# A change to a kernel

A Trainium2 kernel in Tile for eight cores. Each change is traced through the code before it is run; then its result is given, and at the end why.

## The reference

~~~python
import numpy as np
import jax
import jax.numpy as jnp
def _softmax(x, axis=-1):
    return jax.nn.softmax(x, axis=axis)
def _gelu(x):
    return jax.nn.gelu(x, approximate=True)
def _silu(x):
    return jax.nn.silu(x)
def _sigmoid(x):
    return jax.nn.sigmoid(x)
def _layernorm(x, axis=-1, eps=1e-5):
    m = jnp.mean(x, axis=axis, keepdims=True)
    v = jnp.var(x, axis=axis, keepdims=True)
    return (x - m) / jnp.sqrt(v + eps)
def _scatter_add(tgt, idx, src, axis=0):
    return tgt.at[idx].add(src)
def _segment_sum(src, seg, n):
    return jax.ops.segment_sum(src, seg, n)
kernel_name = 'mk_conv_seq_d1_conv_nchw512_d5b107'
def setup_float32(seed: int = 0):
    np.random.seed(seed)
    _w = jnp.asarray
    def _rec_inputs():
        import jax
        import jax.numpy as jnp
        _gk = jax.random.key(0)
        x = 7.22e-05 + 1 * jax.random.normal(jax.random.fold_in(_gk, 1), (16, 512, 32, 32), jnp.float32)
        return x
    x = _rec_inputs()
    def _L0_conv_setup():
        import jax, jax.numpy as jnp
        import numpy as np
        NUM_HEADS = 8
        NUM_GROUPS = 32
        EPS = 1e-05
        def group_norm(x, scale, bias):
            b, c, t = x.shape
            xg = x.reshape(b, NUM_GROUPS, c // NUM_GROUPS, t)
            mean = xg.mean(axis=(2, 3), keepdims=True)
            var = xg.var(axis=(2, 3), keepdims=True)
            xn = ((xg - mean) * jax.lax.rsqrt(var + EPS)).reshape(b, c, t)
            return xn * scale[None, :, None] + bias[None, :, None]
        key = jax.random.key(0)
        ks = jax.random.split(key, 3)
        b, c, h, w = (16, 512, 32, 32)
        x = jax.random.normal(ks[0], (b, c, h, w), dtype=jnp.float32)
        gn_scale = jnp.ones((c,), jnp.float32)
        gn_bias = jnp.zeros((c,), jnp.float32)
        w_qkv = jax.random.normal(ks[1], (3 * c, c), jnp.float32) * c ** (-0.5)
        b_qkv = jnp.zeros((3 * c,), jnp.float32)
        w_proj = jax.random.normal(ks[2], (c, c), jnp.float32) * c ** (-0.5)
        b_proj = jnp.zeros((c,), jnp.float32)
        return {'x': x, 'gn_scale': gn_scale, 'gn_bias': gn_bias, 'w_qkv': w_qkv, 'b_qkv': b_qkv, 'w_proj': w_proj, 'b_proj': b_proj}
    _L0_conv_all = _L0_conv_setup()
    _L0_conv_in = {k: v for k, v in _L0_conv_all.items() if k in ('gn_scale', 'gn_bias', 'w_qkv', 'b_qkv', 'w_proj', 'b_proj', )}
    del _L0_conv_all
    return {
        "x": x,
        "L0_conv_gn_scale": _L0_conv_in["gn_scale"],
        "L0_conv_gn_bias": _L0_conv_in["gn_bias"],
        "L0_conv_w_qkv": _L0_conv_in["w_qkv"],
        "L0_conv_b_qkv": _L0_conv_in["b_qkv"],
        "L0_conv_w_proj": _L0_conv_in["w_proj"],
        "L0_conv_b_proj": _L0_conv_in["b_proj"],
    }
def reference_float32(x, L0_conv_gn_scale, L0_conv_gn_bias, L0_conv_w_qkv, L0_conv_b_qkv, L0_conv_w_proj, L0_conv_b_proj):
    import jax
    import jax.numpy as jnp
    def _L0_conv_ref(x, gn_scale, gn_bias, w_qkv, b_qkv, w_proj, b_proj):
        import jax, jax.numpy as jnp
        import numpy as np
        NUM_HEADS = 8
        NUM_GROUPS = 32
        EPS = 1e-05
        def group_norm(x, scale, bias):
            b, c, t = x.shape
            xg = x.reshape(b, NUM_GROUPS, c // NUM_GROUPS, t)
            mean = xg.mean(axis=(2, 3), keepdims=True)
            var = xg.var(axis=(2, 3), keepdims=True)
            xn = ((xg - mean) * jax.lax.rsqrt(var + EPS)).reshape(b, c, t)
            return xn * scale[None, :, None] + bias[None, :, None]
        b, c, h, w = x.shape
        t = h * w
        xf = x.reshape(b, c, t)
        xn = group_norm(xf, gn_scale, gn_bias)
        qkv = jnp.einsum('oc,bct->bot', w_qkv, xn) + b_qkv[None, :, None]
        dh = c // NUM_HEADS
        qkv = qkv.reshape(b * NUM_HEADS, 3 * dh, t)
        q, k, v = jnp.split(qkv, 3, axis=1)
        scale = dh ** (-0.25)
        logits = jnp.einsum('bct,bcs->bts', q * scale, k * scale)
        weight = jax.nn.softmax(logits.astype(jnp.float32), axis=-1).astype(logits.dtype)
        attn = jnp.einsum('bts,bcs->bct', weight, v)
        attn = attn.reshape(b, c, t)
        out = jnp.einsum('oc,bct->bot', w_proj, attn) + b_proj[None, :, None]
        return (xf + out).reshape(b, c, h, w)
    def _gn(v, G=32, eps=1e-5):
        B_, C_, H_, W_ = v.shape
        g = v.reshape(B_, G, C_ // G, H_, W_)
        m = jnp.mean(g, axis=(2, 3, 4), keepdims=True)
        s = jnp.var(g, axis=(2, 3, 4), keepdims=True)
        return ((g - m) / jnp.sqrt(s + eps)).reshape(v.shape)
    def _ln_c(v, eps=1e-6):
        m = jnp.mean(v, axis=1, keepdims=True)
        s = jnp.var(v, axis=1, keepdims=True)
        return (v - m) / jnp.sqrt(s + eps)
    def _ln_t(v, eps=1e-5):
        m = jnp.mean(v, axis=-1, keepdims=True)
        s = jnp.var(v, axis=-1, keepdims=True)
        return (v - m) / jnp.sqrt(s + eps)
    def _to_tokens(v):
        B_, C_, H_, W_ = v.shape
        return v.reshape(B_, C_, H_ * W_).transpose(0, 2, 1)
    def _from_tokens(t, like):
        B_, C_, H_, W_ = like.shape
        return t.transpose(0, 2, 1).reshape(B_, C_, H_, W_)
    x = _L0_conv_ref(x, L0_conv_gn_scale, L0_conv_gn_bias, L0_conv_w_qkv, L0_conv_b_qkv, L0_conv_w_proj, L0_conv_b_proj)
    return x
_drawn_inputs = setup_float32
def setup_float32(seed=0):
    import zlib
    import numpy as np
    out = dict(_drawn_inputs(seed))
    spreads = {'L0_conv_gn_scale': (1.0, 0.545),
     'L0_conv_gn_bias': (0.0, 0.1),
     'L0_conv_b_qkv': (0.0, 0.1),
     'L0_conv_b_proj': (0.0, 0.1)}
    factors = {}
    for name, (base, spread) in spreads.items():
        noise = np.random.default_rng([zlib.crc32(name.encode()), seed]).standard_normal(out[name].shape)
        drawn = base * np.exp(spread * noise) if base else spread * noise
        out[name] = jnp.asarray(drawn.astype(out[name].dtype))
    for name, factor in factors.items():
        out[name] = (out[name] * factor).astype(out[name].dtype)
    return out
def setup_inputs():
    return {k: jnp.asarray(v).astype(jnp.bfloat16) for k, v in setup_float32(0).items()}
def reference(**inputs):
    out = reference_float32(**{k: v.astype(jnp.float32) for k, v in inputs.items()})
    return jax.tree.map(lambda v: v.astype(jnp.bfloat16), out)
~~~

## The kernel

This version passes the check below.

~~~python
import contextlib
import numpy as np
import concourse.bass as bass
from concourse import mybir
from concourse.masks import make_identity
from concourse.replica_groups import get_cc_xor_peer_info
BF = mybir.dt.bfloat16
F32 = mybir.dt.float32
ALU = mybir.AluOpType
ACT = mybir.ActivationFunctionType
ENG = mybir.EngineType
PSUM = bass.MemoryType.PSUM
NCORE = 8
IMG = 2
C = 512
T = 1024
CT = 4
NT = 8
NP = 4
EPS = 1e-5
ARMS = 512
ROUNDS = [(0, 0, 512, False), (0, 512, 512, False), (1, 0, 512, False), (1, 512, 256, True), (1, 768, 256, True)]
AHEAD = 12
LO, HI = slice(0, 64), slice(64, 128)
HALF = (LO, HI)
def input_shard_spec():
    return {"x": (("core_a", "core_b", "hbm"), None, None, None)}
def sync_dep():
    return mybir.DependencyInfo(mybir.DependencyClass.Sync, mybir.DependencyReason.DATA)
def kernel(tc, ins, outs):
    nc = tc.nc
    x = ins["x"].rearrange("b c h w -> b c (h w)")
    wqkv, wproj = ins["L0_conv_w_qkv"], ins["L0_conv_w_proj"]
    out = outs[0].rearrange("b c h w -> b c (h w)")
    grp = np.kron(np.eye(8, dtype=np.float32), np.full((16, 16), 1.0 / 16, np.float32))
    grp_d = nc.inline_tensor(grp, name="grp_c")
    recv = nc.dram_tensor("recv_buf", [NCORE, IMG, C, T], BF)
    with contextlib.ExitStack() as st:
        pool = lambda *a, **k: st.enter_context(tc.tile_pool(*a, **k))
        const = pool(name="const", bufs=1)
        raw = pool(name="raw", bufs=1)
        big = pool(name="big", bufs=1)
        work = pool(name="work", bufs=2)
        ppool = pool(name="pp", bufs=AHEAD + 2)
        opool = pool(name="op", bufs=1)
        ps_s = pool(name="ps_s", bufs=2, space=PSUM)
        ps_1 = pool(name="ps_1", bufs=1, space=PSUM)
        recv_sb = {r: opool.tile([128, NCORE - 1, CT, n], BF, name=f"recv_sb{r}")
                   for r, (_, _, n, sb) in enumerate(ROUNDS) if sb}
        cc = st.enter_context(tc.collective(
            replica_groups=[list(range(NCORE))],
            shared_outs=[recv[:, :, :, :]] + [t[:] for t in recv_sb.values()], sems=len(ROUNDS)))
        st.enter_context(tc.manual_schedule(engines={ENG.PE, ENG.Activation, ENG.DVE, ENG.Pool, ENG.SP}))
        def relay(before, after):
            nop = nc.gpsimd.nop()
            tc.add_manual_dep(nop.ins, before.ins.name, sync_dep(), reason="row tiles share a bank")
            tc.add_manual_dep(after.ins, nop.ins.name, sync_dep(), reason="row tiles share a bank")
        x_sb = [big.tile([128, CT, T], BF, name=f"x{i}") for i in range(IMG)]
        xn = [big.tile([128, CT, T], BF, tag=("late" if i == 0 else "xn1"), name=f"xn{i}") for i in range(IMG)]
        wq_raw = raw.tile([128, NP, 3, C], BF, name="wq_raw")
        wp_raw = raw.tile([128, CT, C], BF, name="wp_raw")
        ident_f = raw.tile([128, 128], F32, name="ident_f")
        warm = raw.tile([128, 512], BF, name="warm")
        grp_sb = const.tile([128, 128], F32, name="grp")
        gam = const.tile([128, CT], BF, name="gam")
        bet = const.tile([128, CT], BF, name="bet")
        bqk = const.tile([128, 2, NP], BF, name="bqk")
        bv = const.tile([128, 8, 64], BF, name="bv")
        bp = const.tile([128, CT], BF, name="bp")
        xv = [x[i].rearrange("(ct p) t -> p ct t", p=128) for i in range(IMG)]
        wv = wqkv.rearrange("(j two t d) c -> j two d t c", j=NP, two=2, t=3)
        bq_v = ins["L0_conv_b_qkv"].rearrange("(j two t d) -> two d t j", j=NP, two=2, t=3)
        def load_w(j, eng):
            for two in range(2):
                eng.dma_start(out=wq_raw[HALF[two], j], in_=wv[j, two])
        nc.vector.memset(warm[:], 0.0)
        for ct in range(CT):
            nc.sync.dma_start(out=x_sb[0][:, ct, :], in_=xv[0][:, ct, :])
        load_w(0, nc.sync)
        nc.sync.dma_start(out=grp_sb[:], in_=grp_d[:, :])
        load_w(1, nc.sync)
        make_identity(nc, ident_f[:])
        nc.gpsimd.dma_start(out=gam[:], in_=ins["L0_conv_gn_scale"].rearrange("(ct p) -> p ct", p=128))
        nc.gpsimd.dma_start(out=bet[:], in_=ins["L0_conv_gn_bias"].rearrange("(ct p) -> p ct", p=128))
        for two in range(2):
            for t in (1, 0):
                nc.gpsimd.dma_start(out=bqk[HALF[two], t, :], in_=bq_v[two, :, t])
        nc.gpsimd.dma_start(out=bv[:], in_=ins["L0_conv_b_qkv"].rearrange("(o h t d) -> t o h d", o=1, t=3, d=64)[2].to_broadcast([128, 8, 64]))
        load_w(2, nc.sync)
        nc.sync.dma_start(out=x_sb[1][:], in_=xv[1])
        load_w(3, nc.sync)
        nc.sync.dma_start(out=wp_raw[:], in_=wproj.rearrange("(ot p) c -> p ot c", p=128))
        nc.gpsimd.dma_start(out=bp[:], in_=ins["L0_conv_b_proj"].rearrange("(ct p) -> p ct", p=128))
        ident = const.tile([128, 128], BF, name="ident")
        nc.vector.tensor_copy(ident[:], ident_f[:])
        mhalf = const.tile([128, CT], F32, name="mhalf")
        nc.gpsimd.memset(mhalf[:], -0.5)
        wT = big.tile([128, CT, NP, 3, 128], BF, name="wT")
        wpT = big.tile([128, CT, C], BF, name="wpT")
        class Norm:
            def __init__(self, i):
                self.i = i
                self.st = work.tile([128, CT, 2, 6], F32, tag="st", name="st")
                self.mv = work.tile([128, CT, 2], F32, tag="mv", name="mv")
            def stats(self, ct, halves=(0, 1)):
                for hf in halves:
                    nc.vector.bn_stats(self.st[:, ct, hf, :], x_sb[self.i][:, ct, hf * 512:hf * 512 + 512])
            def moments(self, cts):
                for ct in cts:
                    nc.vector.bn_aggr(self.mv[:, ct, :], self.st[:, ct])
                sq = work.tile([128, CT], F32, tag="sq0", name="sq0")
                sl = slice(cts[0], cts[-1] + 1, max(1, cts[-1] - cts[0]) if len(cts) == 2 else 1)
                nc.vector.tensor_tensor(sq[:, sl], self.mv[:, sl, 0], self.mv[:, sl, 0], ALU.mult)
                nc.vector.tensor_tensor(self.mv[:, sl, 1], self.mv[:, sl, 1], sq[:, sl], ALU.add)
            def group(self, psum_tile):
                nc.tensor.matmul(psum_tile, lhsT=grp_sb[:], rhs=self.mv[:].rearrange("p a b -> p (a b)"), start=True, stop=True)
                self.g = work.tile([128, CT, 2], F32, tag="g", name="g")
                nc.vector.tensor_copy(self.g[:].rearrange("p a b -> p (a b)"), psum_tile)
                sq = work.tile([128, CT], F32, tag="sq", name="sq")
                var = work.tile([128, CT], F32, tag="var", name="var")
                nc.vector.tensor_tensor(sq[:], self.g[:, :, 0], self.g[:, :, 0], ALU.mult)
                nc.vector.scalar_tensor_tensor(var[:], self.g[:, :, 1], EPS, sq[:], ALU.add, ALU.subtract)
                self.rstd = work.tile([128, CT], F32, tag="rstd", name="rstd")
                nc.gpsimd.tensor_tensor(self.rstd[:], var[:], mhalf[:], ALU.pow)
            def affine(self):
                self.a = work.tile([128, CT], F32, tag="ga", name="ga")
                nc.vector.tensor_tensor(self.a[:], self.rstd[:], gam[:], ALU.mult)
                self.b = work.tile([128, CT], F32, tag="gb", name="gb")
                nc.vector.tensor_tensor(self.b[:], self.g[:, :, 0], self.a[:], ALU.mult)
                nc.vector.tensor_tensor(self.b[:], bet[:], self.b[:], ALU.subtract)
            def apply(self, ct, act=False, c=slice(0, T)):
                i = self.i
                if act:
                    nc.scalar.activation(xn[i][:, ct, c], x_sb[i][:, ct, c], ACT.Identity, bias=self.b[:, ct:ct + 1], scale=self.a[:, ct:ct + 1])
                else:
                    nc.vector.tensor_scalar(xn[i][:, ct, c], x_sb[i][:, ct, c], self.a[:, ct:ct + 1], self.b[:, ct:ct + 1], ALU.mult, ALU.add)
        q = [big.tile([128, NP, T], BF, name=f"q{i}") for i in range(IMG)]
        k = [big.tile([128, NP, T], BF, name=f"k{i}") for i in range(IMG)]
        vT = [big.tile([128, NT, 8, 66], BF, name=f"v{i}") for i in range(IMG)]
        attn = [big.tile([128, NT, 8, 64], BF, name="attn0"), None]
        rden = const.tile([128, IMG, NT, 8], F32, name="rden")
        def one_bank(tag, shape, dt=F32, name="bank"):
            return ps_1.tile(shape, dt, tag=tag, name=name)
        def m_pair(shape, dt=F32, tag="m"):
            return [ps_1.tile(shape, dt, tag=f"{tag}{u}", name=f"{tag}{u}_ps") for u in range(2)]
        def warm_up(n):
            ps = one_bank("av1", [128, 512], name="warm_ps")
            for _ in range(n):
                nc.tensor.matmul(ps[:], lhsT=warm[:, 0:128], rhs=warm[:], start=True, stop=True)
        def w_tr_wide(j):
            ps = ps_s.tile([128, 3, CT, 128], BF, tag="s", name="ps_w")
            for t in (1, 0, 2):
                for ct in range(CT):
                    nc.tensor.transpose(ps[:, t, ct, :], wq_raw[:, j, t, ct * 128:ct * 128 + 128], ident[:])
            for t in (1, 0, 2):
                nc.scalar.copy(wT[:, :, j, t, :], ps[:, t])
        def evac_qk(i, typ, j, u, ps, act=False):
            dst = (q, k)[typ][i][:, j, u * 512:u * 512 + 512]
            if act:
                nc.scalar.activation(dst, ps[:], ACT.Identity, bias=bqk[:, typ, j:j + 1])
            else:
                nc.vector.tensor_scalar(dst, ps[:], bqk[:, typ, j:j + 1], None, ALU.add)
        def evac_v(i, j, u, ps):
            nc.vector.tensor_tensor(vT[i][:, 4 * u:4 * u + 4, 2 * j:2 * j + 2, 0:64],
                                    ps[:].rearrange("p s (h d) -> p s h d", d=64),
                                    bv[:, 2 * j:2 * j + 2, :].unsqueeze(1).to_broadcast([128, 4, 2, 64]), ALU.add)
        def qk_full(typ, u, tag, act):
            ps = one_bank(tag, [128, 512])
            for ct in range(CT):
                nc.tensor.matmul(ps[:], lhsT=wT[:, ct, 0, typ, :], rhs=xn[0][:, ct, u * 512:u * 512 + 512], start=ct == 0, stop=ct == CT - 1)
            evac_qk(0, typ, 0, u, ps, act)
        def v_full(u):
            ps = one_bank(f"m{u}", [128, 4, 128])
            for s in range(4):
                for ct in range(CT):
                    nc.tensor.matmul(ps[:, s, :], lhsT=xn[0][:, ct, (4 * u + s) * 128:(4 * u + s) * 128 + 128], rhs=wT[:, ct, 0, 2, :],
                                     start=(s == 0 and ct == 0), stop=(s == 3 and ct == CT - 1), skip_group_check=True)
            evac_v(0, 0, u, ps)
        class Swap:
            def __init__(self, shape, steps, evac, pre=None, tag="m"):
                self.shape, self.steps, self.evac, self.pre, self.tag = shape, steps, evac, pre, tag
                self.ps = None
            def phase(self, ph, part=0, parts=1):
                if ph == 0 and part == 0:
                    self.ps = m_pair(self.shape, tag=self.tag)
                    self.lists = [list(self.steps(u, self.ps[u])) for u in range(2)]
                n = len(self.lists[0])
                mm = None
                for idx in range(n * part // parts, n * (part + 1) // parts):
                    for hf in range(2):
                        u = hf ^ ph
                        o, lhsT, rhs = self.lists[u][idx]
                        mm = nc.tensor.matmul(o, lhsT=lhsT[HALF[hf]], rhs=rhs[HALF[hf]], start=(ph == 0 and idx == 0),
                                              stop=(ph == 1 and idx == n - 1), skip_group_check=True)
                        if ph == 1 and idx == 0 and hf == 0:
                            relay(self.last, mm)
                self.last = mm
                if ph == 1 and part == parts - 1:
                    for u in range(2):
                        self.evac(u, self.ps[u])
        def qk_task(i, typ, j):
            def steps(u, ps):
                for ct in range(CT):
                    yield ps[:], wT[:, ct, j, typ, :], xn[i][:, ct, u * 512:u * 512 + 512]
            return Swap([128, 512], steps, lambda u, ps: evac_qk(i, typ, j, u, ps))
        def v_task(i, j):
            def steps(u, ps):
                for s in range(4):
                    for ct in range(CT):
                        yield ps[:, s, :], xn[i][:, ct, (4 * u + s) * 128:(4 * u + s) * 128 + 128], wT[:, ct, j, 2, :]
            return Swap([128, 4, 128], steps, lambda u, ps: evac_v(i, j, u, ps))
        def tr_task(srcs, dst, cts=range(CT), act=()):
            def run():
                n = len(srcs)
                ps = m_pair([128, n, len(cts), 64], BF, tag="av")
                for a, src in enumerate(srcs):
                    for c, ct in enumerate(cts):
                        for u in range(2):
                            nc.tensor.transpose(ps[u][:, a, c, :], src[HALF[u], ct * 128:ct * 128 + 128], ident[HALF[u], HALF[u]])
                for u in range(2):
                    if u in act:
                        nc.scalar.copy(dst(u), ps[u][:])
                    else:
                        nc.vector.tensor_copy(dst(u), ps[u][:])
            return run
        def w_task(j):
            return tr_task([wq_raw[:, j, t] for t in range(3)], lambda u: wT[:, :, j, :, HALF[u]].rearrange("p ct t o -> p t ct o"))
        wp_task = tr_task([wp_raw[:, t] for t in range(CT)], lambda u: wpT[:].rearrange("p ct (t o) -> p t ct o", o=128)[:, :, :, HALF[u]])
        stage = {}
        attnT = {}
        pending = []
        def attn_tr(i, a, cts=range(CT), act=()):
            def run():
                if (i, a) not in attnT:
                    attnT[(i, a)] = work.tile([128, CT, 2, 128], BF, tag="attnT", name="attnT")
                t = attnT[(i, a)]
                srcs = [attn[i][:, 2 * a + b].rearrange("p h d -> p (h d)") for b in range(2)]
                tr_task(srcs, lambda u: t[:, cts[0]:cts[-1] + 1, :, HALF[u]].rearrange("p ct b t -> p b ct t"), cts, act)()
            return run
        def find_round(i, a):
            r = next(r for r, (ri, c0, n, _) in enumerate(ROUNDS) if ri == i and c0 <= a * 256 < c0 + n)
            if r not in stage:
                flat = opool.tile([128, CT * 512], BF, tag="stage", bufs=2, name="stage")
                stage[r] = flat[:, 0:CT * ROUNDS[r][2]].rearrange("p (ct t) -> p ct t", ct=CT)
            return r, a * 256 - ROUNDS[r][1]
        def proj_task(i, a):
            def steps(u, ps):
                for o in range(2):
                    for ct in range(CT):
                        yield ps[:, o, :], wpT[:, ct, (2 * u + o) * 128:(2 * u + o) * 128 + 128], attnT[(i, a)][:, ct].rearrange("p b t -> p (b t)")
            def evac(u, ps):
                r, off = find_round(i, a)
                for o in range(2):
                    ot = 2 * u + o
                    nc.vector.scalar_tensor_tensor(stage[r][:, ot, off:off + 256], ps[:, o, :], bp[:, ot:ot + 1],
                                                   x_sb[i][:, ot, a * 256:a * 256 + 256], ALU.add, ALU.add)
                if u == 1 and off + 256 == ROUNDS[r][2]:
                    pending.append(r)
            return Swap([128, 2, 256], steps, evac)
        def send(r):
            i, c0, n, sb = ROUNDS[r]
            nc.sync.dma_start(out=out[i].rearrange("(ot p) t -> p ot t", p=128)[:, :, c0:c0 + n], in_=stage[r])
            for arm in tc.SwitchCoreId([ENG.Pool, ENG.SP], n=ARMS):
                me = arm.logical % NCORE
                if me:
                    peer = get_cc_xor_peer_info(arm.logical, me, node_id_4=arm.node_id_4)
                    dst = recv_sb[r][:, me - 1] if sb else recv[me, i].rearrange("(ot p) t -> p ot t", p=128)[:, :, c0:c0 + n]
                    cc.remote_dma(dst, stage[r], remote_sem=cc.sems[r], pid=peer.peer_pid,
                                  routing_id=peer.peer_routing_id, dma_engine_mask=peer.peer_dma_mask)
                    continue
                inc = sum(bin(get_cc_xor_peer_info(arm.logical + s, s, node_id_4=arm.node_id_4).peer_dma_mask).count("1")
                          for s in range(1, NCORE))
                if r == 0:
                    cc.wait_entry_barrier(synchronizes=[recv[:, :, :, :]])
                if sb:
                    cc.wait_inc(cc.sems[r], inc, acquire=[recv_sb[r][:]])
                    for s in range(1, NCORE):
                        nc.sync.dma_start(out=out[IMG * s + i].rearrange("(ot p) t -> p ot t", p=128)[:, :, c0:c0 + n],
                                          in_=recv_sb[r][:, s - 1])
                else:
                    src = recv[1:NCORE, i, :, c0:c0 + n]
                    cc.wait_inc(cc.sems[r], inc, acquire=[src])
                    nc.sync.dma_start(out=out.rearrange("(r i) c t -> r i c t", i=IMG)[1:NCORE, i, :, c0:c0 + n], in_=src)
        order = [(0, j, a) for j in range(NP) for a in range(4)]
        order += [(1, j, a) for j in range(2) for a in range(3)]
        order += [(1, j, a) for j in range(2, NP) for a in range(2)]
        order += [(1, j, 2) for j in range(2, NP)] + [(1, j, 3) for j in range(NP)]
        NG = len(order)
        N = 4 * NG
        P = {}
        AV = {}
        nxt = [0]
        done = [0]
        def half(m):
            i, j, a = order[m // 4]
            return i, j, 2 * a + (m % 4) // 2, m % 2
        clock = [0.0]
        exp_end = {-2: 0.0, -1: 0.0}
        have = {(0, 0): 0.0}
        def pe(ns):
            clock[0] += ns
        def s_next(extra=False):
            m = nxt[0]
            if m >= N or m - done[0] > AHEAD:
                return
            i, j, tt, h = half(m)
            if have[(i, j)] > clock[0] and m - done[0] > 4:
                return
            if extra and exp_end[m - 2] + 60 > clock[0]:
                return
            nxt[0] += 1
            clock[0] = max(clock[0], exp_end[m - 2] + 60) + 264
            exp_end[m] = max(exp_end[m - 1], clock[0] + 180) + 960
            ps = ps_s.tile([128, 2, 4, 128], F32, tag="s", name="s_ps")
            for s in range(4):
                for u in range(2):
                    nc.tensor.matmul(ps[:, u, s, :], lhsT=k[i][HALF[u], j, (4 * h + s) * 128:(4 * h + s) * 128 + 128],
                                     rhs=q[i][HALF[u], j, tt * 128:tt * 128 + 128], start=s == 0, stop=s == 3, skip_group_check=True)
            P[m] = ppool.tile([128, 2, 4, 128], BF, tag="p", name="p")
            nc.scalar.activation(P[m][:], ps[:], ACT.Exp, scale=0.125)
        def av_run(g, seq):
            for hs, typ in seq:
                m = 4 * g + hs
                i, j, tt, h = half(m)
                mm = None
                for s in range(4):
                    for hf in range(2):
                        u = hf ^ typ
                        mm = nc.tensor.matmul(AV["ps"][u][:, hs // 2, :], lhsT=P[m][HALF[hf], u, s, :],
                                              rhs=vT[i][HALF[hf], 4 * h + s, 2 * j + u, 0:65],
                                              start=(hs == 0 and typ == 0 and s == 0), stop=(hs == 3 and typ == 0 and s == 3),
                                              skip_group_check=True)
                        if s == 0 and hf == 0 and typ != AV["typ"]:
                            relay(AV["mm"], mm)
                            AV["typ"] = typ
                AV["mm"] = mm
                pe(132)
        def normalise(g):
            i, j, a = order[g]
            rd = [rden[:, i, 2 * a:2 * a + 2, 2 * j + u] for u in range(2)]
            for u in range(2):
                nc.vector.reciprocal(rd[u], AV["ps"][u][:, :, 64])
            for u in range(2):
                nc.vector.tensor_tensor(attn[i][:, 2 * a:2 * a + 2, 2 * j + u, :], AV["ps"][u][:, :, 0:64],
                                        rd[u].unsqueeze(2).to_broadcast([128, 2, 64]), ALU.mult)
        n0, n1 = Norm(0), Norm(1)
        junk = work.tile([128, T], BF, tag="junk", name="junk")
        n0.stats(0)
        n0.moments((0,))
        n0.stats(2)
        nc.scalar.activation(junk[:], x_sb[0][:, 1, :], ACT.Square, scale=1.0 / 32, accum_out=n0.mv[:, 1, 1:2])
        nc.scalar.activation(junk[:], x_sb[0][:, 1, :], ACT.Identity, scale=1.0 / 1024, accum_out=n0.mv[:, 1, 0:1])
        n0.stats(3)
        n0.moments((2, 3))
        warm_up(20)
        w_tr_wide(0)
        n0.group(one_bank("m0", [128, 2 * CT])[:])
        n0.affine()
        w_tr_wide(1)
        warm_up(6)
        for hf in range(2):
            for ct in range(CT):
                n0.apply(ct, act=ct == 3, c=slice(hf * 512, hf * 512 + 512))
        for i in range(IMG):
            nc.gpsimd.memset(vT[i][:, :, :, 64:65], 1.0)
        qk_full(1, 0, "m0", False)
        qk_full(0, 0, "m1", True)
        qk_full(1, 1, "av0", False)
        s_next()
        qk_full(0, 1, "av1", False)
        s_next()
        v_full(0)
        v_full(1)
        s_next()
        W = {(i, j): [qk_task(i, 1, j), qk_task(i, 0, j), v_task(i, j)] for i in range(IMG) for j in range(NP)}
        slots = []
        for ij in [(0, 1), (0, 2), (0, 3), (1, 0), (1, 1)]:
            slots += [(t, ij if n == 1 else None) for n, t in enumerate(W[ij])]
        PJ = lambda i, a: (proj_task(i, a), None)
        (k2, q2, v2), (k3, q3, v3) = W[(1, 2)], W[(1, 3)]
        slots += [(k2, None), PJ(0, 0), PJ(0, 1), (q2, (1, 2)), (v2, None), (k3, None), (q3, (1, 3)), (v3, None),
                  PJ(0, 2), PJ(0, 3), None, PJ(1, 0), PJ(1, 1), PJ(1, 2)]
        slots += [None] * (NG - len(slots))
        have = {ij: 1e12 for ij in W}
        have[(0, 0)] = 0.0
        between = {0: w_task(2), 1: w_task(3), 2: wp_task}
        after_a = {1 + ct: (lambda ct=ct: n1.stats(ct)) for ct in range(CT)}
        for g, t in [(15, (0, 0)), (16, (0, 1)), (22, (0, 2)), (23, (0, 3)), (25, (1, 0)), (26, (1, 1)), (27, (1, 2))]:
            between[g] = attn_tr(*t)
        def g1():
            n1.moments((0, 1, 2, 3))
            n1.group(one_bank("av0", [128, 2 * CT])[:])
        def g2():
            n1.affine()
            n1.apply(0)
            n1.apply(1)
        def g3():
            n1.apply(2)
            n1.apply(3)
        between[5] = g1
        after_a[6] = g2
        after_a[7] = g3
        F = {"typ": 0}
        def f_steps(u, srcs):
            for o in range(2):
                ot = 2 * u + o
                for c in srcs:
                    if c == "x":
                        yield F["ps"][u][:, o, :], ident, x_sb[1][:, ot, 768:1024]
                    else:
                        yield F["ps"][u][:, o, :], wpT[:, c, ot * 128:ot * 128 + 128], attnT[(1, 3)][:, c].rearrange("p b t -> p (b t)")
        def f_phase(typ, srcs, first=False):
            if first:
                F["ps"] = m_pair([128, 2, 256])
            lists = [list(f_steps(u, srcs)) for u in range(2)]
            mm = None
            for idx in range(len(lists[0])):
                for hf in range(2):
                    u = hf ^ typ
                    o, lhsT, rhs = lists[u][idx]
                    mm = nc.tensor.matmul(o, lhsT=lhsT[HALF[hf]], rhs=rhs[HALF[hf]], start=first and idx == 0, stop=False, skip_group_check=True)
                    if idx == 0 and hf == 0 and typ != F["typ"]:
                        relay(F["last"], mm)
                        F["typ"] = typ
            F["last"] = mm
            pe(132 * len(lists[0]))
        filler = {(NG - 2, 0): lambda: f_phase(0, ("x", 0, 1), first=True), (NG - 2, 1): lambda: f_phase(1, ("x", 0, 1)),
                  (NG - 1, 0): lambda: f_phase(1, (2,)), (NG - 1, 1): lambda: f_phase(0, (2,))}
        between[NG - 3] = attn_tr(1, 3, range(2))
        between[NG - 2] = attn_tr(1, 3, range(2, 3))
        task = None
        clock[0] = exp_end[2] - 1500
        for g in range(NG):
            if order[g][0] == 1 and attn[1] is None:
                attn[1] = big.tile([128, NT, 8, 64], BF, tag="late", name="attn1")
            done[0] = 4 * g
            if task:
                task[0].phase(1, 0, 2)
                pe(530)
            s_next()
            if task:
                task[0].phase(1, 1, 2)
                pe(530)
                if task[1]:
                    have[task[1]] = clock[0] + 1500
            if g in after_a:
                after_a[g]()
            AV["ps"] = m_pair([128, 2, 65], tag="av")
            AV["typ"] = 0
            av_run(g, [(0, 0), (1, 0)])
            s_next()
            if (g, 0) in filler:
                filler[(g, 0)]()
            av_run(g, [(0, 1), (1, 1)])
            s_next(extra=True)
            av_run(g, [(2, 1), (3, 1)])
            s_next()
            if (g, 1) in filler:
                filler[(g, 1)]()
            av_run(g, [(2, 0), (3, 0)])
            normalise(g)
            task = slots[g]
            while pending:
                send(pending.pop(0))
            if task:
                task[0].phase(0)
                pe(1060)
            else:
                s_next(extra=True)
            s_next()
            if g in between:
                between[g]()
                pe(280)
            if not task:
                s_next(extra=True)
        attn_tr(1, 3, range(3, 4), act=(1,))()
        r, off = find_round(1, 3)
        t = attnT[(1, 3)][:, 3].rearrange("p b t -> p (b t)")
        for u in range(2):
            for o in range(2):
                ot = 2 * u + o
                nc.tensor.matmul(F["ps"][u][:, o, :], lhsT=wpT[:, 3, ot * 128:ot * 128 + 128], rhs=t, start=False, stop=o == 1, skip_group_check=True)
            for o in range(2):
                ot = 2 * u + o
                dst = stage[r][:, ot, off:off + 256]
                if u:
                    nc.scalar.activation(dst, F["ps"][u][:, o, :], ACT.Identity, bias=bp[:, ot:ot + 1])
                else:
                    nc.vector.tensor_scalar(dst, F["ps"][u][:, o, :], bp[:, ot:ot + 1], None, ALU.add)
        send(r)
~~~

## The check

Each version is built for the chip and then run in the instruction-level simulator with its race detector on. The run must end, and the outputs must be finite and agree with the reference within bounds. A version can fail by a data race, a semaphore race, a deadlock, NaN or inf, wrong values, a read of memory that it has not written, or a refusal by the build. The simulator fills memory that was never written with NaN and refuses most reads of bytes that still belong to an earlier tile. Tile gives a tile its slot at its first write; tiles of one tag take their slots in the order in which the code first writes them, while other ready work may be reordered; a deadlock over slots is found when the kernel is built.

## Change 1, to the kernel above

~~~diff
--- before.py
+++ after.py
@@ -19,7 +19,8 @@
 NP = 4
 EPS = 1e-5
 ARMS = 512
-ROUNDS = [(0, 0, 512, False), (0, 512, 512, False), (1, 0, 512, False), (1, 512, 256, True), (1, 768, 256, True)]
+ROUNDS = [(0, 0, 512, False), (0, 512, 512, False), (1, 0, 256, False), (1, 256, 256, False),
+          (1, 512, 256, True), (1, 768, 256, True)]
 AHEAD = 12
 LO, HI = slice(0, 64), slice(64, 128)
 HALF = (LO, HI)
@@ -87,8 +88,9 @@
                 nc.gpsimd.dma_start(out=bqk[HALF[two], t, :], in_=bq_v[two, :, t])
         nc.gpsimd.dma_start(out=bv[:], in_=ins["L0_conv_b_qkv"].rearrange("(o h t d) -> t o h d", o=1, t=3, d=64)[2].to_broadcast([128, 8, 64]))
         load_w(2, nc.sync)
-        nc.sync.dma_start(out=x_sb[1][:], in_=xv[1])
         load_w(3, nc.sync)
+        for c in (slice(0, 2), slice(2, 4)):
+            nc.sync.dma_start(out=x_sb[1][:, c], in_=xv[1][:, c])
         nc.sync.dma_start(out=wp_raw[:], in_=wproj.rearrange("(ot p) c -> p ot c", p=128))
         nc.gpsimd.dma_start(out=bp[:], in_=ins["L0_conv_b_proj"].rearrange("(ct p) -> p ct", p=128))
         ident = const.tile([128, 128], BF, name="ident")
@@ -112,7 +114,7 @@
                 sl = slice(cts[0], cts[-1] + 1, max(1, cts[-1] - cts[0]) if len(cts) == 2 else 1)
                 nc.vector.tensor_tensor(sq[:, sl], self.mv[:, sl, 0], self.mv[:, sl, 0], ALU.mult)
                 nc.vector.tensor_tensor(self.mv[:, sl, 1], self.mv[:, sl, 1], sq[:, sl], ALU.add)
-            def group(self, psum_tile):
+            def group(self, psum_tile, act=False):
                 nc.tensor.matmul(psum_tile, lhsT=grp_sb[:], rhs=self.mv[:].rearrange("p a b -> p (a b)"), start=True, stop=True)
                 self.g = work.tile([128, CT, 2], F32, tag="g", name="g")
                 nc.vector.tensor_copy(self.g[:].rearrange("p a b -> p (a b)"), psum_tile)
@@ -121,7 +123,12 @@
                 nc.vector.tensor_tensor(sq[:], self.g[:, :, 0], self.g[:, :, 0], ALU.mult)
                 nc.vector.scalar_tensor_tensor(var[:], self.g[:, :, 1], EPS, sq[:], ALU.add, ALU.subtract)
                 self.rstd = work.tile([128, CT], F32, tag="rstd", name="rstd")
-                nc.gpsimd.tensor_tensor(self.rstd[:], var[:], mhalf[:], ALU.pow)
+                if act:
+                    std = work.tile([128, CT], F32, tag="std", name="std")
+                    nc.scalar.activation(std[:], var[:], ACT.Sqrt)
+                    nc.vector.reciprocal(self.rstd[:], std[:])
+                else:
+                    nc.gpsimd.tensor_tensor(self.rstd[:], var[:], mhalf[:], ALU.pow)
             def affine(self):
                 self.a = work.tile([128, CT], F32, tag="ga", name="ga")
                 nc.vector.tensor_tensor(self.a[:], self.rstd[:], gam[:], ALU.mult)
@@ -147,13 +154,15 @@
             ps = one_bank("av1", [128, 512], name="warm_ps")
             for _ in range(n):
                 nc.tensor.matmul(ps[:], lhsT=warm[:, 0:128], rhs=warm[:], start=True, stop=True)
+        w_ps = {}
         def w_tr_wide(j):
-            ps = ps_s.tile([128, 3, CT, 128], BF, tag="s", name="ps_w")
+            w_ps[j] = ps_s.tile([128, 3, CT, 128], BF, tag="s", name="ps_w")
             for t in (1, 0, 2):
                 for ct in range(CT):
-                    nc.tensor.transpose(ps[:, t, ct, :], wq_raw[:, j, t, ct * 128:ct * 128 + 128], ident[:])
-            for t in (1, 0, 2):
-                nc.scalar.copy(wT[:, :, j, t, :], ps[:, t])
+                    nc.tensor.transpose(w_ps[j][:, t, ct, :], wq_raw[:, j, t, ct * 128:ct * 128 + 128], ident[:])
+        def w_evac(j, ts):
+            for t in ts:
+                nc.scalar.copy(wT[:, :, j, t, :], w_ps[j][:, t])
         def evac_qk(i, typ, j, u, ps, act=False):
             dst = (q, k)[typ][i][:, j, u * 512:u * 512 + 512]
             if act:
@@ -179,7 +188,7 @@
         class Swap:
             def __init__(self, shape, steps, evac, pre=None, tag="m"):
                 self.shape, self.steps, self.evac, self.pre, self.tag = shape, steps, evac, pre, tag
-                self.ps = None
+                self.ps = self.key = None
             def phase(self, ph, part=0, parts=1):
                 if ph == 0 and part == 0:
                     self.ps = m_pair(self.shape, tag=self.tag)
@@ -256,7 +265,9 @@
                                                    x_sb[i][:, ot, a * 256:a * 256 + 256], ALU.add, ALU.add)
                 if u == 1 and off + 256 == ROUNDS[r][2]:
                     pending.append(r)
-            return Swap([128, 2, 256], steps, evac)
+            task = Swap([128, 2, 256], steps, evac)
+            task.key = (i, a)
+            return task
         def send(r):
             i, c0, n, sb = ROUNDS[r]
             nc.sync.dma_start(out=out[i].rearrange("(ot p) t -> p ot t", p=128)[:, :, c0:c0 + n], in_=stage[r])
@@ -352,54 +363,59 @@
         nc.scalar.activation(junk[:], x_sb[0][:, 1, :], ACT.Identity, scale=1.0 / 1024, accum_out=n0.mv[:, 1, 0:1])
         n0.stats(3)
         n0.moments((2, 3))
+        spare = work.tile([128, 1], F32, tag="spare", name="spare")
+        nc.vector.memset(spare[:], 1.0)
+        nc.scalar.activation(spare[:], spare[:], ACT.Sqrt)
         warm_up(20)
         w_tr_wide(0)
-        n0.group(one_bank("m0", [128, 2 * CT])[:])
+        w_evac(0, (1,))
+        n0.group(one_bank("m0", [128, 2 * CT])[:], act=True)
         n0.affine()
         w_tr_wide(1)
-        warm_up(6)
+        w_evac(0, (0, 2))
+        w_evac(1, (1, 0, 2))
+        nc.scalar.activation(spare[:], spare[:], ACT.Exp)
+        w_tr_wide(2)
         for hf in range(2):
             for ct in range(CT):
                 n0.apply(ct, act=ct == 3, c=slice(hf * 512, hf * 512 + 512))
+        w_tr_wide(3)
         for i in range(IMG):
             nc.gpsimd.memset(vT[i][:, :, :, 64:65], 1.0)
         qk_full(1, 0, "m0", False)
+        w_evac(2, (1, 0, 2))
         qk_full(0, 0, "m1", True)
         qk_full(1, 1, "av0", False)
         s_next()
+        w_evac(3, (1, 0, 2))
+        v_full(0)
+        s_next()
+        v_full(1)
         qk_full(0, 1, "av1", False)
         s_next()
-        v_full(0)
-        v_full(1)
-        s_next()
         W = {(i, j): [qk_task(i, 1, j), qk_task(i, 0, j), v_task(i, j)] for i in range(IMG) for j in range(NP)}
+        PJ = lambda i, a: (proj_task(i, a), None)
+        seq = []
+        for ij in [(0, 1), (0, 2), (0, 3), (1, 0), (1, 1), (1, 2), (1, 3)]:
+            seq += [(t, ij if n == 1 else None) for n, t in enumerate(W[ij])]
+        seq[-2:-2] = [PJ(0, a) for a in range(4)]
+        extra = {3: None, 4: None, 6: None}
         slots = []
-        for ij in [(0, 1), (0, 2), (0, 3), (1, 0), (1, 1)]:
-            slots += [(t, ij if n == 1 else None) for n, t in enumerate(W[ij])]
-        PJ = lambda i, a: (proj_task(i, a), None)
-        (k2, q2, v2), (k3, q3, v3) = W[(1, 2)], W[(1, 3)]
-        slots += [(k2, None), PJ(0, 0), PJ(0, 1), (q2, (1, 2)), (v2, None), (k3, None), (q3, (1, 3)), (v3, None),
-                  PJ(0, 2), PJ(0, 3), None, PJ(1, 0), PJ(1, 1), PJ(1, 2)]
-        slots += [None] * (NG - len(slots))
-        have = {ij: 1e12 for ij in W}
-        have[(0, 0)] = 0.0
-        between = {0: w_task(2), 1: w_task(3), 2: wp_task}
-        after_a = {1 + ct: (lambda ct=ct: n1.stats(ct)) for ct in range(CT)}
-        for g, t in [(15, (0, 0)), (16, (0, 1)), (22, (0, 2)), (23, (0, 3)), (25, (1, 0)), (26, (1, 1)), (27, (1, 2))]:
-            between[g] = attn_tr(*t)
-        def g1():
-            n1.moments((0, 1, 2, 3))
-            n1.group(one_bank("av0", [128, 2 * CT])[:])
-        def g2():
-            n1.affine()
-            n1.apply(0)
-            n1.apply(1)
-        def g3():
-            n1.apply(2)
-            n1.apply(3)
-        between[5] = g1
-        after_a[6] = g2
-        after_a[7] = g3
+        for g in range(NG):
+            slots.append(seq.pop(0) if seq else None)
+            if g in extra:
+                extra[g] = seq.pop(0)
+        slots[24], slots[26], slots[28] = PJ(1, 0), PJ(1, 1), PJ(1, 2)
+        have.update({ij: 1e12 for ij in W if ij != (0, 0)})
+        between = {2: wp_task}
+        for g, t in enumerate(slots):
+            for i, a in [(0, 0), (0, 1), (0, 2), (0, 3), (1, 0), (1, 1), (1, 2)]:
+                if t and t[0].key == (i, a):
+                    between[g - 1] = attn_tr(i, a)
+        after_a = {0: lambda: n1.stats(0), 1: lambda: n1.stats(1), 2: lambda: (n1.stats(2), n1.stats(3)),
+                   3: lambda: n1.moments((0, 1, 2, 3)),
+                   4: lambda: (n1.affine(), n1.apply(0), n1.apply(1)), 5: lambda: (n1.apply(2), n1.apply(3))}
+        before_b = {3: lambda: n1.group(one_bank("m0", [128, 2 * CT])[:])}
         F = {"typ": 0}
         def f_steps(u, srcs):
             for o in range(2):
@@ -445,7 +461,11 @@
                     have[task[1]] = clock[0] + 1500
             if g in after_a:
                 after_a[g]()
-            AV["ps"] = m_pair([128, 2, 65], tag="av")
+            if g >= NG - 2:
+                wide = ps_s.tile([128, 2, 512], F32, tag="s", name="av_wide")
+                AV["ps"] = [wide[:, u, 0:130].rearrange("p (g c) -> p g c", c=65) for u in range(2)]
+            else:
+                AV["ps"] = m_pair([128, 2, 65], tag="av")
             AV["typ"] = 0
             av_run(g, [(0, 0), (1, 0)])
             s_next()
@@ -458,6 +478,8 @@
             if (g, 1) in filler:
                 filler[(g, 1)]()
             av_run(g, [(2, 0), (3, 0)])
+            if g in before_b:
+                before_b[g]()
             normalise(g)
             task = slots[g]
             while pending:
@@ -473,6 +495,16 @@
                 pe(280)
             if not task:
                 s_next(extra=True)
+            if g in extra:
+                t, ij = extra[g]
+                t.tag = "av"
+                t.phase(0)
+                pe(1060)
+                s_next(extra=True)
+                t.phase(1)
+                pe(1060)
+                if ij:
+                    have[ij] = clock[0] + 1500
         attn_tr(1, 3, range(3, 4), act=(1,))()
         r, off = find_round(1, 3)
         t = attnT[(1, 3)][:, 3].rearrange("p b t -> p (b t)")
~~~

### Trace

1. The diff, in order.
   - `ROUNDS` goes from 5 to 6 entries: (1,0,512) splits into (1,0,256) and (1,256,256). This touches `cc.sems`, `stage` and `recv_sb` keys, now 4 and 5.
   - `load_w(3)` moves ahead of image 1's load, which becomes two DMAs of two `ct` each.
   - `group(act=True)` uses Sqrt and reciprocal, with a new work tag `std`.
   - `w_tr_wide` and `w_evac` are split and now cover j = 0..3 on `ps_s` tag "s".
   - `Swap.key` is added and `proj_task` sets it.
   - In the prologue, `spare` is added, `warm_up(6)` goes, and `v_full(0)`, `v_full(1)` move before `qk_full(0,1)`.
   - `seq`, `extra`, `slots`, `between`, `after_a` and `before_b` replace the old tables.
   - The last two groups take their AV accumulators from `ps_s`.
   - The `extra` tasks run both phases on tag "av".

2. Rounds. `sems=len(ROUNDS)` gives 6, and `recv_sb` still has two tiles of 7·4·256·2 = 14336 B. `find_round(1,0)` gives r=2, offset 0; `find_round(1,1)` gives r=3, offset 256-256=0; (1,2) gives 4; (1,3) gives 5. Each satisfies `off + 256 == ROUNDS[r][2]`. The DRAM rounds read `recv[1:NCORE, i, :, c0:c0+n]`, the same columns that their arms write. A `stage` tile two rounds later takes its slot after the earlier sends. The indices agree.

3. Sqrt path. `var` is written by VectorE, `std` by ScalarE, `self.rstd` by VectorE; all are SBUF fp32 tiles of [128,4], legal for both engines. `spare` is memset before its first Sqrt, then read again by Exp, so nothing is read unwritten. The Trainium skill's ScalarE page says sets switch with a table load that the compiler's back end places. `n1.group` keeps the `pow` path with `mhalf`. The growth is two small tags, so no space sum is needed.

4. Do the four wide transposes starve slots? Tag "s" has two slots: j=0 takes A, j=1 takes B, j=2 needs A after `w_evac(0,(1,))` and `w_evac(0,(0, 2))`, both printed before `w_tr_wide(2)`. j=3 needs B after `w_evac(1,...)`, also earlier. The first `s_next` needs A after `w_evac(2,...)`, printed before it; the second needs B after `w_evac(3,...)`, printed before it. ScalarE's Sqrt for image 0 waits for the group matmul, which stands before `w_tr_wide(1)` on TensorE. No cycle appears here.

5. Does the reordered prologue read q too early? m=0 reads k columns 0..511 and q columns 0..127; m=1 reads k 512..1023; m=2 reads q 128..255. These come from `qk_full(1,0)`, `qk_full(0,0)` and `qk_full(1,1)`, all earlier. `qk_full(0,1)`, which fills q 512..1023, precedes the loop. That is closed by the printed order.

6. The slot table by hand. `seq` starts with 7·3 = 21 tasks; inserting four at `[-2:-2]` puts k(1,3) at 18, PJ(0,0..3) at 19..22, q(1,3) at 23, v(1,3) at 24. Groups 3, 4, 6 also take `extra` items 4, 6 and 9. From g=7 the index is g+3: slot 15 is k(1,3), slots 16..19 are PJ(0,0..3), slot 20 is q(1,3), slot 21 is v(1,3). Then slots 24, 26, 28 are overwritten with PJ(1,0), PJ(1,1), PJ(1,2).

7. Are image 1's inputs ready? `n1.stats` run at g=0..2, moments and group at g=3, affine and apply at 4 and 5. The first image 1 task, item 9, is `extra[6]`. At g=3 `before_b` takes `m0` after slot 2's phase 1 evacuated it and before slot 3's phase 0. The extra's "av" pair comes after `normalise(g)` read the previous AV tiles, and its evacuation precedes the next group's pair. These orders hold.

8. Now `between[g - 1] = attn_tr(i, a)`. PJ(0,0) at slot 16 gives `between[15]`; image 0's groups are g=0..15, so all its heads are written. PJ(1,0) at slot 24 gives `between[23]`. Which groups write `attn[1]` for a=0?

9. `order` is untouched. Groups 16..21 are (1,0,0..2), (1,1,0..2). Then `for j in range(2, NP) for a in range(2)` gives g=22 (1,2,0), g=23 (1,2,1), g=24 (1,3,0), g=25 (1,3,1). Groups 26 and 27 are (1,2,2) and (1,3,2). So heads 6 and 7 of token tiles 0 and 1 are written by `normalise(24)`, as `attn[i][:, 2 * a:2 * a + 2, 2 * j + u, :]` with j=3, u=0,1.

10. At g=23 the loop runs `normalise(23)`, then `between[g]()`, which is `attn_tr(1, 0)` over all four `ct`. Its `srcs` are `attn[1][:, 0]` and `attn[1][:, 1]` flattened to 512 columns; `ct=3` reads columns 384..511, which are heads 6 and 7. Does any line write them before? `attn[1]` is allocated at g=16 under tag "late"; groups 16..23 cover j=0,1 and, for j=2, a=0 and 1, hence heads 0..5 only. There is no memset of `attn1`. The transposes precede the writer in program order, and the manual schedule covers TensorE and VectorE, so no dependency can make them wait for group 24.

11. What those bytes hold: "late" has one slot, first used by `xn0`, 8192 B, which `attn1` (8·8·64·2 = 8192 B) takes over. Columns 384..511 of tiles 0 and 1 therefore still hold `xn0` data. That is a read of another tile's bytes, on every core and every schedule.

12. The other new keys: PJ(1,1) at slot 26 gives `between[25]`, after `normalise(25)` wrote (1,3,1). PJ(1,2) at slot 28 gives `between[27]`, after g=27. Both are complete. Only a=0 is early, by one group.

13. The wide AV tile. At g=30 and 31 a [128,2,512] fp32 tile is 4096 B, two banks, so u=0 and u=1 lie in different banks. Could two later score tiles need its slot before `normalise`? At g=30 `done[0]` is 120 and the last m is 127, inside `AHEAD`; whether scores remain depends on the modelled clock, which is not worked through here. A stuck slot is possible but not shown.

14. Weighing: the early transpose is fixed by the tables alone. The slot question in step 13 would surface at build time, but rests on a clock that normally runs scores well ahead. The forecast is that the run stops at the first transpose of `attn[1]` with `ct=3` in group 23, on a read of bytes still belonging to `xn0`.

Verdict before the run: it reads memory that it has not written, or goes out of bounds (chance of passing: 3 in 100).

### Result

The version gave wrong values.

~~~text
AssertionError: relative error 2.279931e-01 > 2e-2
assert 0.2279931202037402 < 0.02
~~~

## Trying a fix

Steps 8 to 11 found it: `attn_tr(1, 0)` at g=23 precedes `normalise(24)`. The leftover `xn0` values were read unrefused, hence error 2.279931e-01 against 2e-2. The transpose must follow group 24; moving `slots[24]` to 25 also moves its derived `between` key.

~~~diff
--- before.py
+++ after.py
@@ -406,5 +406,5 @@
             if g in extra:
                 extra[g] = seq.pop(0)
-        slots[24], slots[26], slots[28] = PJ(1, 0), PJ(1, 1), PJ(1, 2)
+        slots[25], slots[26], slots[28] = PJ(1, 0), PJ(1, 1), PJ(1, 2)
         have.update({ij: 1e12 for ij in W if ij != (0, 0)})
         between = {2: wp_task}
~~~

The key becomes `between[24]`, after `normalise(24)` has written heads 6 and 7. PJ(1,0) finishes at the start of g=26, before PJ(1,1) takes the `m` pair and before `attn_tr(1, 2)` at g=27 reuses its `attnT` slot. The keys 25 and 27 stay. The modelled clock and hence score order shift slightly, which could touch the wide AV slots, but a deadlock there is unlikely. A smaller second value fault could have been hidden. Chance of passing: 91 in 100.

The patched version passed the check.

The run confirms that ordering `attn_tr(1, 0)` after group 24 is enough for this check, and that no second fault that this check finds lay behind it; the patched version was not run on a chip. The patch cures the fault. It places the first image 1 projection one group later: `slots[24]` stays empty, and PJ(1,0) and PJ(1,1) stand in adjacent slots. The rest of change 1 stays.

## Why change 1 failed

The deciding rule is that of Tile's own dependencies: Tile makes a read wait only for a writer that precedes it in program order. In the passing kernel `(25, (1, 0))` put the transpose after group 24, so the same `order` was safe. A chip would give wrong values too, since the program itself reads too early.

The trace in hindsight. Steps 8 to 11 found the cause; the forecast in step 14 misjudged how it shows. Step 11 says "That is a read of another tile's bytes, on every core and every schedule", and step 14 builds its forecast of a refusal on that. `attn[1]` is a new tile under "late", first written by `normalise(16)`, so by group 23 the slot had passed to `attn1`, and the read goes through `attn1` itself, but `attn1` had not written these bytes. The simulator refuses most reads of bytes that still belong to an earlier tile, but it did not object to these transposes. Step 11 had already noted that the leftover bytes came from `xn0`. They are finite, and that points to wrong values.

Step 13 left a slot question open on the wide AV tile. The failing version was built and ran to the comparison with those lines, and the patched version keeps them and passes, so no deadlock arises there in either build.

The slot counts in step 6 and the sizes in steps 11 and 13 recount correctly.

To carry over. When a change moves a read of a tile that is filled in parts to an earlier place, list the writer of each part that the read covers and confirm that the last of them comes before the read in program order. Where the simulator does not refuse the read, as with the TensorE transposes here, unwritten parts may read as finite leftovers and give wrong values.
